# A change to a kernel

A Trainium2 kernel in raw Bass. Each change is traced through the code before it is run; then its result is given, and at the end why.

## The inputs

The reference program's inputs, by name, type and shape:

~~~text
x: float32 [2, 64, 96, 96]
L0_conv_n1_g: float32 [64]
L0_conv_n1_b: float32 [64]
L0_conv_w3: float32 [64, 1, 3, 3]
L0_conv_b3: float32 [64]
L0_conv_w5: float32 [64, 1, 5, 5]
L0_conv_b5: float32 [64]
L0_conv_w7: float32 [64, 1, 7, 7]
L0_conv_b7: float32 [64]
L0_conv_gate_w: float32 [64, 64]
L0_conv_gate_b: float32 [64]
L0_conv_proj_w: float32 [64, 64]
L0_conv_proj_b: float32 [64]
L0_conv_n2_g: float32 [64]
L0_conv_n2_b: float32 [64]
L0_conv_q_w: float32 [64, 64]
L0_conv_q_b: float32 [64]
L0_conv_k_w: float32 [64, 64]
L0_conv_k_b: float32 [64]
L0_conv_v_w: float32 [64, 64]
L0_conv_v_b: float32 [64]
~~~

## The kernel

This version passes the check below. Parts that the changes do not touch are left out, as marked.

~~~python
from contextlib import ExitStack
import numpy as np
import concourse.bass as bass
from concourse import mybir
F32 = mybir.dt.float32
F16 = mybir.dt.float16
ALU = mybir.AluOpType
ACT = mybir.ActivationFunctionType
AX = mybir.AxisListType
RMAX = bass.bass_isa.ReduceOp.max
B, C, H, W = 2, 64, 96, 96
P = 128
N = H * W
HR = H // 2
NHALF = HR * W
PAD = 3
XR = HR + 2 * PAD
HW_ = W + 2 * PAD
EPS = 1e-5
CH = 512
HCH = CH // 2
NCH = NHALF // CH
NBLK = N // CH
NPAIR = N // (2 * P)
NQT = CH // P
NVIS = NQT * NCH
GP = 4
NG = NPAIR // GP
NSLOT = 8
H_ACT = 4
MX_FROM = 4
MX_STATS = 2 * NCH - MX_FROM
TAPS = 49
STRIPS = 8
SROWS = HR // STRIPS
NTAPPED = 5
AHEAD = 4
ROW_SUMS = 6
RECS = 4
LATE_TAPS, LATE_STRIPS = 7, STRIPS // 2
POOL_UNITS = [(t, s) for t in range(1, TAPS - LATE_TAPS) for s in range(STRIPS)]
EARLY_UNITS = len(POOL_UNITS)
POOL_UNITS += [(t, s) for t in range(TAPS - LATE_TAPS, TAPS) for s in range(LATE_STRIPS, STRIPS)]
DVE_UNITS = [(t, s) for t in range(TAPS - LATE_TAPS, TAPS) for s in range(LATE_STRIPS)]
UNITS = [20] * (NBLK - 1)
UNITS.append(len(POOL_UNITS) - sum(UNITS))
N_PRM = 12 + 9 + 25 + TAPS
GRP = 32
NGRP = P // GRP
PE_ROUNDS = 9
PE_TAPS = NGRP * PE_ROUNDS
DVE_TAPS = TAPS - PE_TAPS
FIRST_ADD = 2
CROWS = 4
BAND = -(-HR * 5 // 9)
CCH = HR // CROWS
QK_TOP = 2.0 ** 14
ONE = 2.0 ** 14
M_ROW = 1.0 / (ONE * 64)
def program(nc, x, per_channel, gate_w, proj_w, q_w, k_w, v_w, out):
    with ExitStack() as ctx:
        def sb(name, shape, dt=F32):
            return ctx.enter_context(nc.sbuf_tensor(name, shape, dt))
        def sem(name):
            return ctx.enter_context(nc.semaphore(name))
        def flat(t):
            return t.rearrange("p a b -> p (a b)")
        x1_dram = nc.dram_tensor("x1_scratch", (B, C, N), F32, kind="Internal").ap()
        ident = sb("ident", [P, P])
        ident16 = sb("ident16", [P, P], F16)
        ones = sb("ones", [P, P])
        prm = sb("prm", [P, N_PRM])
        G1, B1, G2, B2, B3, B5, B7, GB, PB, VB, QB, KB = range(12)
        w3s = prm[:, 12:21]
        w5s = prm[:, 21:46]
        wc = prm[:, 46:95]
        fold = sb("fold", [P, GRP])
        bsum = sb("bsum", [P, 1])
        wT = sb("wT", [P, 5, P])
        WG, WP, WV, WQ, WK = range(5)
        wstat = sb("wstat", [P, 4])
        wmax = sb("wmax", [P, 4])
        xs = sb("xs", [P, XR, W])
        hp = sb("hp", [P, XR, HW_])
        f = sb("f", [P, NHALF])
        x1 = sb("x1", [P, NHALF])
        bn = sb("bn", [P, NCH, 6])
        mv = sb("mv", [P, 2])
# ... lines 89 to 93 left out
        aff_abs = sb("aff_abs", [P, 2])
        bnd = sb("bnd", [P, 10])
        QQ = sb("QQ", [P, 2, NHALF], F16)
        KK = sb("KK", [P, 2, NHALF], F16)
        one16 = sb("one16", [P, P], F16)
        QS = sb("QS", [P, 2, 3, CH], F16)
        QM = sb("QM", [P, 2, CH], F16)
        E = sb("E", [P, NSLOT, 2, CH])
        mxp = sb("mxp", [P, NQT, NCH])
        m4 = sb("m4", [P, NQT])
        negm = sb("negm", [P, NQT, P], F16)
        accA = sb("accA", [P, 2, CH])
        accB = sb("accB", [P, CH])
        accS = sb("accS", [P, CH])
        tapped = sb("tapped", [P, NTAPPED, SROWS * W])
        pva = sb("pva", [P, HCH])
        pvb = sb("pvb", [P, HCH])
        pvt = sb("pvt", [P, HCH])
        rsum = sb("rsum", [P, HCH])
        rec = sb("rec", [P, HCH])
        xst = sb("xst", [P, 2, HCH])
        ot = sb("ot", [P, 2, HCH])
        V = x1[:].rearrange("p (h t c) -> p h t c", h=2, c=C)
        T = E[:, 0:2, :, :].rearrange("p a b c -> p (a b) c")
        gs = E[:, 2:4, :, :].rearrange("p a b c -> p (a b) c")
        wnat = flat(E[:, 3, :, :])[:, 0:5 * P].rearrange("p (a b) -> p a b", a=5)
        diag = flat(KK[:])[:, 0:2 * PE_TAPS * GRP].bitcast(F32).rearrange("p (a b) -> p a b", b=GRP)
        parts = E[:, 4:8, :, :].rearrange("p a b c -> p (a b) c").rearrange("p (s g) c -> p s g c", s=2)
        QH, QL, KH, KL = QQ[:, 0, :], QQ[:, 1, :], KK[:, 0, :], KK[:, 1, :]
        ps = ctx.enter_context(nc.psum_tensor("ps", [P, 8, CH], F32))
        S_BANK, MX_BANK, ACC_BANK, SUM_BANK = 0, 4, 6, 7
        STAT_BANK = 3
        PROJ_BANK = 3
        x_in = flat(xs[:, PAD:PAD + HR, :])
        prm_in = sem("prm_in")
        mat_in = sem("mat_in")
        x_ready = [sem("x_ready0"), sem("x_ready1")]
        const_ready = sem("const_ready")
        pool_step = sem("pool_step")
        dve_step = sem("dve_step")
        wc_ready = sem("wc_ready")
        diag_ready = sem("diag_ready")
        wt_ps = sem("wt_ps")
        wt_ready = sem("wt_ready")
        wmax_ready = sem("wmax_ready")
        wstat_ready = sem("wstat_ready")
        bn_done = sem("bn_done")
        m4_done = sem("m4_done")
        norm_done = sem("norm_done")
        st_in = sem("st_in")
        st_ps = sem("st_ps")
        var_ready = sem("var_ready")
        root_ready = sem("root_ready")
        aff_ready = sem("aff_ready")
        hp_zero = sem("hp_zero")
        hp_act = sem("hp_act")
        hp_dve = sem("hp_dve")
        cps_ready = sem("cps_ready")
        cps_out = sem("cps_out")
        fold_ready = sem("fold_ready")
        parts_ready = sem("parts_ready")
        folded = sem("folded")
        gate_ready = sem("gate_ready")
        sig_ready = sem("sig_ready")
        fg_ready = sem("fg_ready")
        proj_ready = sem("proj_ready")
        x1_ready = sem("x1_ready")
        x1_stored = sem("x1_stored")
        x1_maxed = sem("x1_maxed")
        h_act = sem("h_act")
        h_dve = sem("h_dve")
        hmax_ready = sem("hmax_ready")
        hmax_all = sem("hmax_all")
        scale_ready = sem("scale_ready")
        qk_ps = sem("qk_ps")
        t_ready = sem("t_ready")
        hi_ready = sem("hi_ready")
        lo_ready = sem("lo_ready")
        qs_in = [sem("qs_in0"), sem("qs_in1")]
        qm_in = [sem("qm_in0"), sem("qm_in1")]
        f_filled = sem("f_filled")
        tap_made = sem("tap_made")
        tap_added = sem("tap_added")
        late_added = sem("late_added")
        v_ps = sem("v_ps")
        v_out = sem("v_out")
        mx_ready = sem("mx_ready")
        mx_free = sem("mx_free")
        nm_ready = sem("nm_ready")
        mb_ready = sem("mb_ready")
# ... lines 184 to 199 left out
        MAT_LOADS = [(w, i, h) for w, i in ((gate_w, WG), (proj_w, WP), (v_w, WV), (q_w, WQ), (k_w, WK))
                     for h in (0, 1)]
        QK_CHUNKS = [(0, 0)] + [(1, c) for c in range(NCH)] + [(0, c) for c in range(1, NCH)]
        def taps(t):
            dy, dx = divmod(t, 7)
            return dy, dx
        def window(t, r0, rows):
            dy, dx = taps(t)
            return hp[:, r0 + dy:r0 + dy + rows, dx:dx + W]
        def blk(b, j):
            return NBLK * b + j
        def slot_of(par, p):
            return (NPAIR * par + p) % NSLOT
        def units_of(j, p):
            first = sum(UNITS[:j])
            return range(first + UNITS[j] * (p - 2) // (NPAIR - 2), first + UNITS[j] * (p - 1) // (NPAIR - 2))
        def strip_of(s):
            return f[:, s * SROWS * W:(s + 1) * SROWS * W]
        def pair0(b, j):
            return NPAIR * blk(b, j)
        block = ctx.enter_context(nc.Block())
        @block.sync
        def _(sp):
            def load_x(b):
                for band, (lo, hi) in enumerate(((0, PAD + BAND), (PAD + BAND, XR))):
                    for h in (0, 1):
                        a, z = max(lo, PAD * (1 - h)), min(hi, XR - PAD * h)
                        r = a - PAD + HR * h
                        sp.dma_start(xs[C * h:C * h + C, a:z, :], x[b, :, r:r + z - a, :]).then_inc(x_ready[band], 16)
# ... lines 229 to 233 left out
            for w, i, h in MAT_LOADS:
                sp.dma_start(wnat[C * h:C * h + C, i, C * h:C * h + C], w[:, :]).then_inc(mat_in, 16)
            def stage_queries(at, half):
                for part, of in ((0, QH), (1, QL)):
                    for h in (0, 1):
                        sp.dma_start(QS[C * h:C * h + C, half, part, :], of[C * half:C * half + C, bass.ds(at, CH)]
                                     ).then_inc(qs_in[half], 16)
            def stage_max_queries(at, half):
                for h in (0, 1):
                    sp.dma_start(QM[C * h:C * h + C, half, :], QH[C * half:C * half + C, bass.ds(at, CH)]
                                 ).then_inc(qm_in[half], 16)
            def first_queries(b):
                sp.wait_ge(hi_ready, 2 * NCH * b + 1)
                stage_max_queries(0, 0)
                stage_max_queries(0, 1)
                sp.wait_ge(lo_ready, 2 * NCH * b + 1)
                stage_queries(0, 0)
            def pixels(at, half, h):
                return bass.ds(at + half * NHALF + h * HCH, HCH)
            def attend(b, i, par, store, queries=True, max_queries=True):
                n = blk(b, 2 * i + par)
                here, after, before = i * CH, (i + 1) * CH, (i - 1) * CH
# ... lines 256 to 269 left out
                if store:
                    store_out(b, i - 1, before, par)
            def store_out(b, i, at, par):
                sp.wait_ge(o_ready, blk(b, 2 * i + par) + 2)
                for h in (0, 1):
                    sp.dma_start(out[b, :, pixels(at, par, h)], ot[C * h:C * h + C, par, :]
                                 ).then_inc(o_stored[par], 16)
            for b in range(B):
# ... lines 278 to 280 left out
                for h in (0, 1):
                    sp.dma_start(x1_dram[b, :, h * NHALF:(h + 1) * NHALF], x1[C * h:C * h + C, :]).then_inc(x1_stored, 16)
                first_queries(b)
                sp.wait_ge(x1_stored, 32 * (b + 1))
# ... lines 285 to 298 left out
        def _(pool):
            nc.gpsimd.memset(ident[:], 0.0).then_inc(pool_step, 1)
            nc.gpsimd.memset(ones[:], 1.0).then_inc(const_ready, 1)
            nc.gpsimd.memset(flat(wnat), 0.0).then_inc(const_ready, 1)
            pool.wait_ge(pool_step, 1)
            nc.gpsimd.affine_select(out=ident[:], in_=ident[:], compare_op=ALU.not_equal, fill=1.0, base=0,
                                    pattern=[[-1, P]], channel_multiplier=1).then_inc(const_ready, 1)
            nc.gpsimd.memset(flat(hp[:]), 0.0).then_inc(hp_zero, 1)
            nc.gpsimd.memset(one16[:], ONE).then_inc(const_ready, 1)
            nc.gpsimd.sem_inc(adda_free, NSLOT)
# ... lines 309 to 315 left out
            def add_a(n, p):
                e = E[:, slot_of(n % 2, p), 0, :]
                pool.wait_ge(e_ready, NPAIR * n + p + 2)
                pool.wait_ge(adda_free, NSLOT + NPAIR * n + p)
                nc.gpsimd.tensor_tensor(accA[:, n % 2, :], accA[:, n % 2, :], e, ALU.add).then_inc(adda_free, 1)
            def first_a(n):
                pool.wait_ge(e_ready, NPAIR * n + 3)
                nc.gpsimd.tensor_tensor(accA[:, n % 2, :], E[:, slot_of(n % 2, 0), 0, :], E[:, slot_of(n % 2, 1), 0, :],
                                        ALU.add).then_inc(adda_free, 2)
            def add_tap(u):
                pool.wait_ge(tap_made, u + 1)
                if u >= STRIPS:
                    pool.wait_ge(tap_added, u + 1 - LATE_STRIPS)
                to = strip_of(POOL_UNITS[u][1])
                nc.gpsimd.tensor_tensor(to, to, tapped[:, u % NTAPPED, :], ALU.add).then_inc(tap_added, 1)
            def total(n):
                pool.wait_ge(adda_free, NSLOT + NPAIR * (n + 1))
                pool.wait_ge(accb_out, n + 1)
                if n:
                    pool.wait_ge(rs_ready, n)
                nc.gpsimd.tensor_tensor(accS[:], accA[:, n % 2, :], accB[:], ALU.add).then_inc(sum_ready, 1)
            def attend(b, j):
                n = blk(b, j)
# ... lines 339 to 341 left out
                for p in range(2, NPAIR):
# ... lines 343 to 346 left out
                    elif j and p == 12:
                        pool.wait_ge(acc_free, 4 * n)
                        if n > 1:
                            pool.wait_ge(o_ready, n)
                        nc.gpsimd.tensor_tensor(pvt[:], pva[:], pvb[:], ALU.add).then_inc(pv_summed, 1)
                    elif j and p == 26:
                        pool.wait_ge(rec_ready, RECS * n)
                        pool.wait_ge(pv_summed, n)
                        nc.gpsimd.tensor_tensor(pvt[:], pvt[:], rec[:], ALU.mult).then_inc(norm_done, 1)
            for b in range(B):
                for c in range(NCH):
                    pool.wait_ge(sig_ready, NCH * b + c + 1)
                    at = f[:, c * CH:(c + 1) * CH]
                    nc.gpsimd.tensor_tensor(at, at, gs[:, c % 3, :], ALU.mult).then_inc(fg_ready, 1)
                pool.wait_ge(hmax_ready, b + 1)
                nc.gpsimd.partition_all_reduce(bnd[:, 1:2], bnd[:, 0:1], P, RMAX).then_inc(hmax_all, 1)
# ... lines 363 to 375 left out
        def _(act):
            act.sem_inc(e_ready, 1)
            def exponentials(n, p):
                m = NPAIR * n + p
                buf = p % 2
                act.wait_ge(s_ready, m + 1)
                act.wait_ge(pv_free, m + 1)
                act.wait_ge(adda_free, m + 1)
                act.wait_ge(addb_free, m + 1)
                nc.scalar.activation(flat(E[:, slot_of(n % 2, p), :, :]),
                                     flat(ps[:, S_BANK + 2 * buf:S_BANK + 2 * buf + 2, :]),
                                     ACT.Exp, scale=bnd[:, 6:7]).then_inc(e_ready, 1)
            def move_pv(n):
                act.wait_ge(pv_free, NSLOT + NPAIR * (n + 1))
                if n:
                    act.wait_ge(pv_summed, n)
                for k, to in enumerate((pva, pvb)):
                    for h in (0, 1):
                        nc.scalar.activation(to[C * h:C * h + C, :], ps[C * k:C * k + C, ACC_BANK, h * HCH:(h + 1) * HCH],
                                             ACT.Copy).then_inc(acc_free, 1)
            def copy_row_sums(n, bank):
                act.wait_ge(rs_ready, n + 1)
                if n:
                    act.wait_ge(rec_ready, RECS * n)
                nc.scalar.activation(rsum[:], ps[:, bank, 0:HCH], ACT.Copy).then_inc(rs_copied, 1)
            def widen_maxima(n):
                act.wait_ge(m4_done, n + 1)
                if n:
                    act.wait_ge(mb_ready, n)
                nc.scalar.activation(negm[:], m4[:].unsqueeze(2).to_broadcast([P, NQT, P]), ACT.Copy, scale=-M_ROW
                                     ).then_inc(nm_ready, 1)
            def place_maxima(n):
                act.wait_ge(mb_ready, n + 1)
                nc.scalar.activation(QS[:, n % 2, 2, :], ps[:, S_BANK, :], ACT.Copy).then_inc(m_ready, 1)
            def make_tap(u):
                t, s = POOL_UNITS[u]
                if u >= NTAPPED:
                    act.wait_ge(tap_added, u + 1 - NTAPPED)
                nc.scalar.activation(tapped[:, u % NTAPPED, :].rearrange("p (y x) -> p y x", x=W),
                                     window(t, s * SROWS, SROWS), ACT.Copy, scale=wc[:, t:t + 1]).then_inc(tap_made, 1)
            def attend(b, j):
                n = blk(b, j)
                for p in range(NPAIR):
                    exponentials(n, p)
                    if p == 1 and j:
                        move_pv(n - 1)
                    if p == ROW_SUMS + 3 and j:
                        copy_row_sums(n - 1, S_BANK)
                    if p == NPAIR - 3 and j + 1 < NBLK:
                        widen_maxima(n + 1)
                    if p == NPAIR - 1 and j + 1 < NBLK:
                        place_maxima(n + 1)
                    if b + 1 < B and p >= 2:
                        for u in units_of(j, p):
                            make_tap(u)
            act.wait_ge(wt_ps, 1)
            nc.scalar.activation(flat(wT[:, 0:4, :]), ps[:, 4, :], ACT.Copy)
            nc.scalar.activation(wT[:, 4, :], ps[:, 5, 0:P], ACT.Copy).then_inc(wt_ready, 1)
            def root(n):
                act.wait_ge(var_ready, n + 1)
                nc.scalar.activation(var[:, 1:2], var[:, 0:1], ACT.Sqrt).then_inc(root_ready, 1)
            def pad_half(b, h):
                act.wait_ge(aff_ready, 2 * b + 1)
                rows, ch = ((PAD, XR), (0, HR + PAD))[h], slice(C * h, C * h + C)
                nc.scalar.activation(hp[ch, rows[0]:rows[1], PAD:PAD + W], xs[ch, rows[0]:rows[1], :], ACT.Identity,
                                     bias=aff[ch, 1:2], scale=aff[ch, 0:1]).then_inc(hp_act, 1)
            root(0)
            act.wait_ge(hp_zero, 1)
            pad_half(0, 0)
            act.wait_ge(hp_act, 1)
            act.wait_ge(hp_dve, 1)
            for c in range(CCH):
                act.wait_ge(cps_ready, c + 1)
                if c >= 2:
                    act.wait_ge(folded, c - 1)
                for r in range(NGRP):
                    a = nc.scalar.activation(parts[:, c % 2, r, 0:CROWS * W], ps[:, NGRP * (c % 2) + r, 0:CROWS * W],
                                             ACT.Copy)
                a.then_inc(parts_ready, 1)
            for b in range(B):
                if b:
                    act.wait_ge(adda_free, NSLOT + pair0(b, 0))
                    act.wait_ge(addb_free, NSLOT + pair0(b, 0))
                for c in range(NCH):
                    n = NCH * b + c
                    act.wait_ge(gate_ready, n + 1)
                    if c >= 3:
                        act.wait_ge(fg_ready, n - 2)
                    nc.scalar.activation(gs[:, c % 3, :], ps[:, c % 3, :], ACT.Sigmoid,
                                         bias=prm[:, GB:GB + 1]).then_inc(sig_ready, 1)
                root(2 * b + 1)
                act.wait_ge(aff_ready, 2 * b + 2)
                nc.scalar.activation(f[:, 0:H_ACT * CH], x1[:, 0:H_ACT * CH], ACT.Identity, bias=aff[:, 3:4],
                                     scale=aff[:, 2:3]).then_inc(h_act, 1)
                act.wait_ge(scale_ready, b + 1)
                for c, (which, chunk) in enumerate(QK_CHUNKS):
                    n = 2 * NCH * b + c
                    by, plus = bnd[:, 4 + which:5 + which], bnd[:, 7 + which:8 + which]
                    act.wait_ge(qk_ps, n + 1)
                    if n >= 4:
                        act.wait_ge(lo_ready, n - 3)
                    nc.scalar.activation(T[:, c % 4, :], ps[:, c % 3, :], ACT.Identity,
                                         bias=plus, scale=by).then_inc(t_ready, 1)
                    nc.scalar.activation((QH, KH)[which][:, chunk * CH:(chunk + 1) * CH], ps[:, c % 3, :], ACT.Identity,
                                         bias=plus, scale=by).then_inc(hi_ready, 1)
                if b + 1 < B:
                    root(2 * (b + 1))
                act.wait_ge(x1_stored, 32 * (b + 1))
                for g in range(NCH):
                    act.wait_ge(v_ps, NCH * b + g + 1)
                    for h in (0, 1):
                        a = nc.scalar.activation(V[:, h, NQT * g:NQT * g + NQT, :], ps[:, ACC_BANK + g % 2, :].rearrange(
                            "p (t h c) -> p h t c", t=NQT, h=2)[:, h], ACT.Copy)
                    a.then_inc(v_out, 1)
                    if b + 1 < B and g in (2, 5):
                        pad_half(b + 1, g // 3)
                if b + 1 < B:
                    act.wait_ge(v_ps, NCH * (b + 1))
                    act.wait_ge(hp_act, 2 * b + 3)
                    nc.scalar.activation(f[:].rearrange("p (y x) -> p y x", x=W), window(0, 0, HR), ACT.Identity,
                                         bias=bsum[:], scale=wc[:, 0:1]).then_inc(f_filled, 1)
                widen_maxima(blk(b, 0))
# ... lines 498 to 503 left out
        def _(dve):
            steps = [0]
            def chain(ins):
                steps[0] += 1
                ins.then_inc(dve_step, 1)
                dve.wait_ge(dve_step, steps[0])
# ... lines 510 to 513 left out
            nc.vector.tensor_copy(ident16[:], ident[:]).then_inc(const_ready, 1)
            nc.vector.tensor_reduce(fold[:], ident[:].rearrange("p (g i) -> p i g", g=NGRP), AX.X, ALU.add
                                    ).then_inc(fold_ready, 1)
            def joint_kernel():
                dve.wait_ge(prm_in, 16)
                for k, src in ((5, w5s), (3, w3s)):
                    o = (7 - k) // 2
                    mid = wc.rearrange("p (y x) -> p y x", x=7)[:, o:o + k, o:o + k]
                    chain(nc.vector.tensor_tensor(mid, mid, src.rearrange("p (y x) -> p y x", x=k), ALU.add))
                chain(nc.vector.tensor_tensor(bsum[:], prm[:, B3:B3 + 1], prm[:, B5:B5 + 1], ALU.add))
                nc.vector.tensor_tensor(bsum[:], bsum[:], prm[:, B7:B7 + 1], ALU.add).then_inc(wc_ready, 1)
            def weight_norms():
                dve.wait_ge(mat_in, 16 * len(MAT_LOADS))
                for k in (0, 1):
                    nc.vector.tensor_reduce(wstat[:, k:k + 1], wnat[:, WQ + k, :], AX.X, ALU.add,
                                            apply_absolute_value=True)
                    last = nc.vector.tensor_reduce(wstat[:, 2 + k:3 + k], prm[:, QB + k:QB + k + 1], AX.X, ALU.max,
                                                   apply_absolute_value=True)
                last.then_inc(wstat_ready, 1)
            def norm(b, second, gamma, beta, col):
# ... lines 534 to 540 left out
                chain(nc.vector.scalar_tensor_tensor(out=tot[:, 1:2], in0=ps[:, STAT_BANK, 2:3], scalar=1.0 / P,
                                                     in1=tot[:, 1:2], op0=ALU.mult, op1=ALU.add))
                nc.vector.tensor_scalar(var[:, 0:1], tot[:, 1:2], EPS, None, ALU.add).then_inc(var_ready, 1)
                dve.wait_ge(root_ready, 2 * b + second + 1)
                chain(nc.vector.reciprocal(tot[:, 1:2], var[:, 1:2]))
# ... lines 546 to 553 left out
            def reduce_max(m, v):
                if v == 0 and m:
                    dve.wait_ge(m4_done, m // NVIS)
                dve.wait_ge(mx_ready, m + 1)
                nc.vector.reduce_max(flat(mxp[:])[:, v:v + 1], flat(ps[:, MX_BANK:MX_BANK + 2, :]), AX.X).then_inc(mx_free, 1)
            def maxima(n):
                dve.wait_ge(mx_free, 1 + NVIS * (n + 1))
                if n:
                    dve.wait_ge(nm_ready, n)
                nc.vector.reduce_max(m4[:], mxp[:], AX.X).then_inc(m4_done, 1)
            def add_b(n, p):
                e = E[:, slot_of(n % 2, p), 1, :]
                dve.wait_ge(e_ready, NPAIR * n + p + 2)
                if p == 0:
                    nc.vector.tensor_copy(ps[:, SUM_BANK, :], e).then_inc(addb_free, 1)
                else:
                    dve.wait_ge(addb_free, NSLOT + NPAIR * n + p)
                    nc.vector.tensor_tensor(ps[:, SUM_BANK, :], ps[:, SUM_BANK, :], e, ALU.add).then_inc(addb_free, 1)
            def sums_out(n):
                dve.wait_ge(addb_free, NSLOT + NPAIR * (n + 1))
                if n:
                    dve.wait_ge(sum_ready, n)
                nc.vector.tensor_copy(accB[:], ps[:, SUM_BANK, :]).then_inc(accb_out, 1)
                dve.wait_ge(accb_out, n + 1)
            def reciprocals(n, k):
                dve.wait_ge(rs_copied, n + 1)
                if n:
                    dve.wait_ge(norm_done, n)
                at = slice(k * HCH // RECS, (k + 1) * HCH // RECS)
                nc.vector.reciprocal(rec[:, at], rsum[:, at]).then_inc(rec_ready, 1)
            def sum_pv(n):
                dve.wait_ge(acc_free, 4 * (n + 1))
                dve.wait_ge(o_ready, n + 1)
                nc.vector.tensor_tensor(pvt[:], pva[:], pvb[:], ALU.add).then_inc(pv_summed, 1)
            def normalize(n):
                dve.wait_ge(rec_ready, RECS * (n + 1))
                dve.wait_ge(pv_summed, n + 1)
                nc.vector.tensor_tensor(pvt[:], pvt[:], rec[:], ALU.mult).then_inc(norm_done, 1)
            def write_out(b, j):
                n = blk(b, j)
                done = (b * (NBLK // 2) + j // 2) * 32
                dve.wait_ge(norm_done, n + 1)
                dve.wait_ge(xst_ready[j % 2], done + 32)
                dve.wait_ge(o_stored[j % 2], done + 32)
                nc.vector.scalar_tensor_tensor(out=ot[:, j % 2, :], in0=pvt[:], scalar=prm[:, VB:VB + 1],
                                               in1=xst[:, j % 2, :], op0=ALU.add, op1=ALU.add).then_inc(o_ready, 1)
            def late_tap(k):
                t, s = DVE_UNITS[k]
                dve.wait_ge(tap_added, EARLY_UNITS)
                if k:
                    dve.wait_ge(late_added, k)
                at = strip_of(s).rearrange("p (y x) -> p y x", x=W)
                nc.vector.scalar_tensor_tensor(out=at, in0=window(t, s * SROWS, SROWS), scalar=wc[:, t:t + 1], in1=at,
                                               op0=ALU.mult, op1=ALU.add).then_inc(late_added, 1)
            def attend(b, j):
                n = blk(b, j)
                add_b(n, 0)
                for p in range(NPAIR):
# ... lines 612 to 621 left out
                    if p + 1 < NPAIR:
                        add_b(n, p + 1)
                    if j == 0 and p < NPAIR - AHEAD and p % 8 == 7:
                        reduce_max(NVIS * (n + 1) + p + p // 8 + 1, p + p // 8 + 1)
                    if p == NPAIR - AHEAD - 1 and j + 1 < NBLK:
                        maxima(n + 1)
                    if j:
                        if p in (11, 14, 17, 20):
                            reciprocals(n - 1, (p - 11) // 3)
                        if p == 13 and b + 1 < B:
                            sum_pv(n - 1)
                        if p == 23 and b + 1 < B:
                            normalize(n - 1)
                        if p == 30:
                            write_out(b, j - 1)
                    if b + 1 < B and j == NBLK - 1:
                        for k in range(len(DVE_UNITS) * p // NPAIR, len(DVE_UNITS) * (p + 1) // NPAIR):
                            late_tap(k)
                sums_out(n)
            def x_stats(b, c):
                if c == 0:
                    dve.wait_ge(x_ready[0], 32 * (b + 1))
                if (c + 1) * CH > BAND * W >= c * CH:
                    dve.wait_ge(x_ready[1], 32 * (b + 1))
                nc.vector.bn_stats(bn[:, c, :], x_in[:, c * CH:(c + 1) * CH]).then_inc(bn_done, 1)
            def pad():
                norm(0, 0, G1, B1, 0)
                dve.wait_ge(aff_ready, 1)
                dve.wait_ge(hp_zero, 1)
                nc.vector.tensor_scalar(hp[C:P, 0:HR + PAD, PAD:PAD + W], xs[C:P, 0:HR + PAD, :], aff[C:P, 0:1],
                                        aff[C:P, 1:2], ALU.mult, ALU.add).then_inc(hp_dve, 1)
                dve.wait_ge(hp_act, 1)
                dve.wait_ge(hp_dve, 1)
            def add_chunk(c):
                dve.wait_ge(folded, c + 1)
                at = f[:, c * CROWS * W:(c + 1) * CROWS * W]
                nc.vector.tensor_tensor(at, at, ps[:, NGRP * (c % 2), 0:CROWS * W], ALU.add).then_inc(cps_out, 1)
                dve.wait_ge(cps_out, c + 1)
            for c in range(NCH):
                x_stats(0, c)
                if c == 0:
                    joint_kernel()
                    weight_norms()
            pad()
            for b in range(B):
                if b == 0:
                    f3 = f[:].rearrange("p (y x) -> p y x", x=W)
                    chain(nc.vector.tensor_scalar(f3, window(0, 0, HR), wc[:, 0:1], bsum[:], ALU.mult, ALU.add))
                    added = 0
                    for t in range(1, DVE_TAPS):
                        chain(nc.vector.scalar_tensor_tensor(out=f3, in0=window(t, 0, HR), scalar=wc[:, t:t + 1],
                                                             in1=f3, op0=ALU.mult, op1=ALU.add))
                        if t >= FIRST_ADD:
                            add_chunk(added)
                            added += 1
                    while added < CCH:
                        add_chunk(added)
                        added += 1
                def x1_stats(c):
                    dve.wait_ge(x1_ready, NCH * b + c + 1)
                    at = x1[:, c * CH:(c + 1) * CH]
                    nc.vector.bn_stats(bn[:, c, :], at).then_inc(bn_done, 1)
                    nc.vector.tensor_reduce(x1_max[:, c:c + 1], at, AX.X, ALU.max,
                                            apply_absolute_value=True).then_inc(x1_maxed, 1)
                for c in range(NCH):
                    n = NCH * b + c
                    dve.wait_ge(proj_ready, n + 1)
                    at = x1[:, c * CH:(c + 1) * CH]
                    nc.vector.scalar_tensor_tensor(out=at, in0=ps[:, PROJ_BANK + c % 2, :], scalar=prm[:, PB:PB + 1],
                                                   in1=x_in[:, c * CH:(c + 1) * CH], op0=ALU.add,
                                                   op1=ALU.add).then_inc(x1_ready, 1)
                    if c:
                        x1_stats(c - 1)
                x1_stats(NCH - 1)
                norm(b, 1, G2, B2, 2)
                dve.wait_ge(x1_maxed, NCH * (b + 1))
                dve.wait_ge(aff_ready, 2 * b + 2)
                chain(nc.vector.tensor_reduce(bnd[:, 0:1], x1_max[:], AX.X, ALU.max))
                chain(nc.vector.tensor_reduce(aff_abs[:], aff[:, 2:4].unsqueeze(2), AX.X, ALU.max,
                                              apply_absolute_value=True))
                nc.vector.scalar_tensor_tensor(out=bnd[:, 0:1], in0=bnd[:, 0:1], scalar=aff_abs[:, 0:1],
                                               in1=aff_abs[:, 1:2], op0=ALU.mult, op1=ALU.add).then_inc(hmax_ready, 1)
                nc.vector.tensor_scalar(f[:, H_ACT * CH:], x1[:, H_ACT * CH:], aff[:, 2:3], aff[:, 3:4], ALU.mult,
                                        ALU.add).then_inc(h_dve, 1)
                dve.wait_ge(hmax_all, b + 1)
                dve.wait_ge(wmax_ready, 1)
                chain(nc.vector.scalar_tensor_tensor(out=bnd[:, 2:4], in0=wmax[:, 0:2], scalar=bnd[:, 1:2],
                                                     in1=wmax[:, 2:4], op0=ALU.mult, op1=ALU.add))
                chain(nc.vector.tensor_scalar(bnd[:, 2:4], bnd[:, 2:4], 1e-12, 1.0 / QK_TOP, ALU.max, ALU.mult))
                chain(nc.vector.reciprocal(bnd[:, 4:6], bnd[:, 2:4]))
# ... lines 712 to 717 left out
                for c in range(NVIS):
                    kc, qt = divmod(c, NQT)
                    if b + 1 < B and c == MX_STATS:
                        norm(b + 1, 0, G1, B1, 0)
                    reduce_max(NVIS * blk(b, 0) + c, NCH * qt + kc)
# ... lines 723 to 730 left out
                write_out(b, NBLK - 1)
        @block.tensor
        def _(pe):
            pe.sem_inc(pv_free, NSLOT)
            pe.wait_ge(const_ready, 5)
            def transpose_weights():
                pe.wait_ge(mat_in, 16 * len(MAT_LOADS))
                for i in range(5):
                    a = nc.tensor.transpose(ps[:, 4 + i // 4, (i % 4) * P:(i % 4 + 1) * P], wnat[:, i, :], ident[:])
                a.then_inc(wt_ps, 1)
            def stats(n):
                pe.wait_ge(st_in, n + 1)
                nc.tensor.matmul(ps[:, STAT_BANK, 0:2], ones[:], mv[:], start=True, stop=True).then_inc(st_ps, 1)
                pe.wait_ge(st_in, n + 2)
                nc.tensor.matmul(ps[:, STAT_BANK, 2:3], ones[:], dev[:, 1:2], start=True, stop=True).then_inc(st_ps, 1)
            def scores(par, p, peers):
                if peers is not None:
                    pe.wait_ge(e_ready, peers + 1)
                keys = slice(p * P, (p + 1) * P)
                for k, (of, part) in enumerate(((KH[:, keys], 0), (KL[:, keys], 0), (KH[:, keys], 1), (one16[:], 2))):
                    for t in (0, 1):
                        rows = slice(C * t, C * t + C)
                        a = nc.tensor.matmul(ps[:, S_BANK + 2 * (p % 2) + t, :], of[rows], QS[rows, par, part, :],
                                             start=(k == 0), stop=(k == 3))
                a.then_inc(s_ready, 1)
            def weigh(par, p, n):
                pe.wait_ge(e_ready, n + 2)
                for t in (0, 1):
                    a = nc.tensor.matmul(ps[C * t:C * t + C, ACC_BANK, :], V[:, t, p, :], E[:, slot_of(par, p), t, :],
                                         start=(p == 0), stop=(p == NPAIR - 1), skip_group_check=True)
                a.then_inc(pv_free, 1)
            def max_scores(half, qt, kc, m):
                pe.wait_ge(mx_free, m + 1)
                for t in (0, 1):
                    rows = slice(C * t, C * t + C)
                    a = nc.tensor.matmul(ps[:, MX_BANK + t, :], QM[rows, half, qt * P:(qt + 1) * P],
                                         KH[rows, kc * CH:(kc + 1) * CH], start=True, stop=True)
                a.then_inc(mx_ready, 1)
            def spread_maxima(n):
                pe.wait_ge(nm_ready, n + 1)
                for q in range(NQT):
                    for h in (0, 1):
                        a = nc.tensor.matmul(ps[C * h:C * h + C, S_BANK, q * P:(q + 1) * P], negm[:, q, 0:C], ident16[:],
                                             start=True, stop=True)
                a.then_inc(mb_ready, 1)
            def row_sums(n, bank):
                pe.wait_ge(sum_ready, n + 1)
                for h in (0, 1):
                    a = nc.tensor.matmul(ps[C * h:C * h + C, bank, 0:HCH], ones[:, 0:C],
                                         accS[:, h * HCH:(h + 1) * HCH], start=True, stop=True)
                a.then_inc(rs_ready, 1)
            def attend(b, i, par, first=False, looks=2):
# ... lines 783 to 788 left out
                def visit(p):
                    if p < NPAIR - AHEAD:
                        if looks:
                            v = p + (p // 8 if first else AHEAD)
                            max_scores(1 - par, v // NCH, v % NCH, NVIS * (n + 1) + v)
                    elif looks == 2:
                        v = p - (NPAIR - AHEAD)
                        max_scores(par, v // NCH, v % NCH, NVIS * (n + 2) + v)
                for p in range(0, NPAIR, 2):
                    if p == 0 and looks:
                        pe.wait_ge(qm_in[1 - par], max_staged)
                    if p == NPAIR - AHEAD and looks == 2:
                        pe.wait_ge(qm_in[par], ahead_staged)
                    visit(p)
                    if p + 2 < NPAIR:
                        if p == ROW_SUMS + 2 and not first:
                            pe.wait_ge(rs_copied, n)
                        scores(par, p + 2, n0 + p + 1)
# ... lines 807 to 809 left out
                        pe.wait_ge(qs_in[1 - par], staged)
                        scores(1 - par, 0, n0 + p + 1)
                        scores(1 - par, 1, n0 + p + 2)
                    visit(p + 1)
                    if p == 0 and not first:
                        pe.wait_ge(acc_free, 4 * n)
                    weigh(par, p, n0 + p)
                    if p == ROW_SUMS and not first:
                        pe.wait_ge(e_ready, n0 + p + 4)
                        row_sums(n - 1, S_BANK)
                    if p == NPAIR - 4 and looks:
                        pe.wait_ge(e_ready, n0 + p + 4)
                        spread_maxima(n + 1)
                    if first and looks and p < NPAIR - AHEAD and p % 8 == 6:
                        v = p + 1 + p // 8 + 1
                        max_scores(1 - par, v // NCH, v % NCH, NVIS * (n + 1) + v)
                    weigh(par, p + 1, n0 + p + 1)
            transpose_weights()
            stats(0)
            pe.wait_ge(diag_ready, 1)
            pe.wait_ge(wt_ready, 1)
            pe.wait_ge(hp_act, 1)
            pe.wait_ge(hp_dve, 1)
            def tap_sums(c):
                if c >= 2:
                    pe.wait_ge(cps_out, c - 1)
                for k in range(PE_ROUNDS):
                    for r in range(NGRP):
                        rows = slice(GRP * r, GRP * r + GRP)
                        for g in range(NGRP):
                            t = NGRP * k + g
                            a = nc.tensor.matmul(
                                ps[GRP * g:GRP * g + GRP, NGRP * (c % 2) + r, 0:CROWS * W].rearrange("p (y x) -> p y x", x=W),
                                diag[rows, t, :], window(DVE_TAPS + t, c * CROWS, CROWS)[rows],
                                start=(k == 0), stop=(k == PE_ROUNDS - 1), tile_position=(GRP * r, GRP * g))
                a.then_inc(cps_ready, 1)
            def fold_sums(c):
                pe.wait_ge(parts_ready, c + 1)
                for r in range(NGRP):
                    a = nc.tensor.matmul(ps[GRP * r:GRP * r + GRP, NGRP * (c % 2), 0:CROWS * W], fold[:],
                                         parts[:, c % 2, r, 0:CROWS * W], start=True, stop=True, tile_position=(0, GRP * r))
                a.then_inc(folded, 1)
            for c in range(CCH):
                tap_sums(c)
                if c:
                    fold_sums(c - 1)
            fold_sums(CCH - 1)
            for b in range(B):
                if b:
                    pe.wait_ge(e_ready, pair0(b, 0) + 1)
                def gate(c):
                    n = NCH * b + c
                    if b == 0:
                        pe.wait_ge(cps_out, CCH)
                    if c >= 3:
                        pe.wait_ge(sig_ready, n - 2)
                    nc.tensor.matmul(ps[:, c % 3, :], wT[:, WG, :], f[:, c * CH:(c + 1) * CH], start=True,
                                     stop=True).then_inc(gate_ready, 1)
                if b:
                    pe.wait_ge(tap_added, len(POOL_UNITS))
                    pe.wait_ge(late_added, len(DVE_UNITS))
                gate(0)
                gate(1)
                if b:
                    row_sums(blk(b, 0) - 1, MX_BANK + 1)
                for c in range(NCH):
                    n = NCH * b + c
                    if c + 2 < NCH:
                        gate(c + 2)
                    pe.wait_ge(fg_ready, n + 1)
                    if c >= 2:
                        pe.wait_ge(x1_ready, n - 1)
                    nc.tensor.matmul(ps[:, PROJ_BANK + c % 2, :], wT[:, WP, :], f[:, c * CH:(c + 1) * CH], start=True,
                                     stop=True).then_inc(proj_ready, 1)
                stats(4 * b + 2)
                pe.wait_ge(h_act, b + 1)
                def block0_maxima(c):
                    kc, qt = divmod(c, NQT)
                    if c == 0:
                        pe.wait_ge(o_ready, NBLK * b + 1)
                        pe.wait_ge(qm_in[0], 32 * (NCH * b + 1))
                    if qt == 0:
                        pe.wait_ge(hi_ready, 2 * NCH * b + kc + 2)
                    max_scores(0, qt, kc, NVIS * blk(b, 0) + c)
                done = 0
                for c, (which, chunk) in enumerate(QK_CHUNKS):
# ... lines 896 to 898 left out
                    if c >= 3:
                        pe.wait_ge(hi_ready, n - 2)
                    nc.tensor.matmul(ps[:, c % 3, :], wT[:, WQ + which, :], f[:, chunk * CH:(chunk + 1) * CH], start=True,
                                     stop=True).then_inc(qk_ps, 1)
                    if c >= MX_FROM:
                        block0_maxima(done)
# ... lines 905 to 909 left out
                for g in range(NCH):
                    if g >= 2:
                        pe.wait_ge(v_out, NCH * b + g - 1)
                    for q in range(max(each, NQT)):
                        if q < each and done < NVIS:
                            block0_maxima(done)
                            done += 1
                        if q < NQT:
                            t = NQT * g + q
                            a = nc.tensor.matmul(ps[:, ACC_BANK + g % 2, q * P:(q + 1) * P],
                                                 f[:, t * P:(t + 1) * P], wT[:, WV, :], start=True, stop=True)
                            if q == NQT - 1:
                                a.then_inc(v_ps, 1)
# ... lines 923 to 939 left out
def kernel(**inputs):
# ... lines 941 to 944 left out
    both = ("n1_g", "n1_b", "n2_g", "n2_b", "b3", "b5", "b7", "gate_b", "proj_b", "v_b", "q_b", "k_b")
    columns = [np.tile(raw[n], 2)[:, None] for n in both]
    columns += [np.tile(raw[n].reshape(C, -1), (2, 1)) for n in ("w3", "w5", "w7")]
# ... lines 948 to 950 left out
    for name, a in given.items():
        arrays[f"in_{name}"] = a = np.ascontiguousarray(a)
        args.append(nc.dram_tensor(f"in_{name}", a.shape, mybir.dt.from_np(a.dtype), kind="ExternalInput").ap())
    out = nc.dram_tensor("out", (B, C, N), F32, kind="ExternalOutput").ap()
# ... lines 955 to 958 left out
~~~

## The check

Each version is built for the chip and then run in the instruction-level simulator with its race detector on. The run must end, and the outputs must be finite and agree with the reference within bounds. A version can fail by a data race, a semaphore race, a deadlock, NaN or inf, wrong values, a read of memory that it has not written, or a refusal by the build. The simulator fills memory that was never written with NaN and refuses most reads of bytes that still belong to an earlier tile. The race detector takes semaphore waits and drains, with what follows from them, as order. Queue order serves between TensorE's matmuls and transposes, except in the row-tile case below; on another engine it does not order a compute instruction's write after an earlier compute instruction's read, whatever the distance. It also counts as data races, when nothing orders them, two engines on one PSUM bank and 32-partition quadrant, reads included; two matmuls from different row tiles of one tiling mode into one bank and quadrant; and two Pool instructions in which different Q7 cores both read or both write the same 16 partitions, the cores being counted from each operand's start partition. A wait on an engine's compute instruction covers its earlier compute instructions. Most reads of SBUF or PSUM bytes last written under another tensor's name are refused, padding included.

## Change 1, to the kernel above

~~~diff
--- before.py
+++ after.py
@@ -47,13 +47,13 @@
 N_PRM = 12 + 9 + 25 + TAPS
 GRP = 32
 NGRP = P // GRP
-PE_ROUNDS = 9
+PE_ROUNDS = 8
 PE_TAPS = NGRP * PE_ROUNDS
 DVE_TAPS = TAPS - PE_TAPS
-FIRST_ADD = 2
-CROWS = 4
+CROWS = [5] * 8 + [4] * 2
+CROW0 = [sum(CROWS[:c]) for c in range(len(CROWS) + 1)]
 BAND = -(-HR * 5 // 9)
-CCH = HR // CROWS
+CCH = len(CROWS)
 QK_TOP = 2.0 ** 14
 ONE = 2.0 ** 14
 M_ROW = 1.0 / (ONE * 64)
@@ -118,7 +118,7 @@
         gs = E[:, 2:4, :, :].rearrange("p a b c -> p (a b) c")
         wnat = flat(E[:, 3, :, :])[:, 0:5 * P].rearrange("p (a b) -> p a b", a=5)
         diag = flat(KK[:])[:, 0:2 * PE_TAPS * GRP].bitcast(F32).rearrange("p (a b) -> p a b", b=GRP)
-        parts = E[:, 4:8, :, :].rearrange("p a b c -> p (a b) c").rearrange("p (s g) c -> p s g c", s=2)
+        parts = flat(QQ[:]).bitcast(F32)[:, 0:2 * NGRP * CH].rearrange("p (s g c) -> p s g c", s=2, g=NGRP)
         QH, QL, KH, KL = QQ[:, 0, :], QQ[:, 1, :], KK[:, 0, :], KK[:, 1, :]
         ps = ctx.enter_context(nc.psum_tensor("ps", [P, 8, CH], F32))
         S_BANK, MX_BANK, ACC_BANK, SUM_BANK = 0, 4, 6, 7
@@ -153,6 +153,7 @@
         fold_ready = sem("fold_ready")
         parts_ready = sem("parts_ready")
         folded = sem("folded")
+        f_added = sem("f_added")
         gate_ready = sem("gate_ready")
         sig_ready = sem("sig_ready")
         fg_ready = sem("fg_ready")
@@ -444,14 +445,21 @@
             pad_half(0, 0)
             act.wait_ge(hp_act, 1)
             act.wait_ge(hp_dve, 1)
+            def take_folded(c):
+                act.wait_ge(folded, c + 1)
+                nc.scalar.activation(x1[:, CROW0[c] * W:CROW0[c + 1] * W], ps[:, NGRP * (c % 2), 0:CROWS[c] * W], ACT.Copy
+                                     ).then_inc(cps_out, 1)
             for c in range(CCH):
                 act.wait_ge(cps_ready, c + 1)
+                n = CROWS[c] * W
                 if c >= 2:
                     act.wait_ge(folded, c - 1)
                 for r in range(NGRP):
-                    a = nc.scalar.activation(parts[:, c % 2, r, 0:CROWS * W], ps[:, NGRP * (c % 2) + r, 0:CROWS * W],
-                                             ACT.Copy)
+                    a = nc.scalar.activation(parts[:, c % 2, r, 0:n], ps[:, NGRP * (c % 2) + r, 0:n], ACT.Copy)
                 a.then_inc(parts_ready, 1)
+                if c:
+                    take_folded(c - 1)
+            take_folded(CCH - 1)
             for b in range(B):
                 if b:
                     act.wait_ge(adda_free, NSLOT + pair0(b, 0))
@@ -653,10 +661,9 @@
                 dve.wait_ge(hp_act, 1)
                 dve.wait_ge(hp_dve, 1)
             def add_chunk(c):
-                dve.wait_ge(folded, c + 1)
-                at = f[:, c * CROWS * W:(c + 1) * CROWS * W]
-                nc.vector.tensor_tensor(at, at, ps[:, NGRP * (c % 2), 0:CROWS * W], ALU.add).then_inc(cps_out, 1)
                 dve.wait_ge(cps_out, c + 1)
+                at = slice(CROW0[c] * W, CROW0[c + 1] * W)
+                nc.vector.tensor_tensor(f[:, at], f[:, at], x1[:, at], ALU.add).then_inc(f_added, 1)
             for c in range(NCH):
                 x_stats(0, c)
                 if c == 0:
@@ -667,16 +674,11 @@
                 if b == 0:
                     f3 = f[:].rearrange("p (y x) -> p y x", x=W)
                     chain(nc.vector.tensor_scalar(f3, window(0, 0, HR), wc[:, 0:1], bsum[:], ALU.mult, ALU.add))
-                    added = 0
                     for t in range(1, DVE_TAPS):
                         chain(nc.vector.scalar_tensor_tensor(out=f3, in0=window(t, 0, HR), scalar=wc[:, t:t + 1],
                                                              in1=f3, op0=ALU.mult, op1=ALU.add))
-                        if t >= FIRST_ADD:
-                            add_chunk(added)
-                            added += 1
-                    while added < CCH:
-                        add_chunk(added)
-                        added += 1
+                    for c in range(CCH):
+                        add_chunk(c)
                 def x1_stats(c):
                     dve.wait_ge(x1_ready, NCH * b + c + 1)
                     at = x1[:, c * CH:(c + 1) * CH]
@@ -834,33 +836,36 @@
                 if c >= 2:
                     pe.wait_ge(cps_out, c - 1)
                 for k in range(PE_ROUNDS):
+                    if c and k == PE_ROUNDS // 2:
+                        fold_sums(c - 1)
                     for r in range(NGRP):
                         rows = slice(GRP * r, GRP * r + GRP)
                         for g in range(NGRP):
                             t = NGRP * k + g
                             a = nc.tensor.matmul(
-                                ps[GRP * g:GRP * g + GRP, NGRP * (c % 2) + r, 0:CROWS * W].rearrange("p (y x) -> p y x", x=W),
-                                diag[rows, t, :], window(DVE_TAPS + t, c * CROWS, CROWS)[rows],
+                                ps[GRP * g:GRP * g + GRP, NGRP * (c % 2) + r, 0:CROWS[c] * W].rearrange(
+                                    "p (y x) -> p y x", x=W),
+                                diag[rows, t, :], window(DVE_TAPS + t, CROW0[c], CROWS[c])[rows],
                                 start=(k == 0), stop=(k == PE_ROUNDS - 1), tile_position=(GRP * r, GRP * g))
                 a.then_inc(cps_ready, 1)
             def fold_sums(c):
                 pe.wait_ge(parts_ready, c + 1)
                 for r in range(NGRP):
-                    a = nc.tensor.matmul(ps[GRP * r:GRP * r + GRP, NGRP * (c % 2), 0:CROWS * W], fold[:],
-                                         parts[:, c % 2, r, 0:CROWS * W], start=True, stop=True, tile_position=(0, GRP * r))
+                    a = nc.tensor.matmul(ps[GRP * r:GRP * r + GRP, NGRP * (c % 2), 0:CROWS[c] * W], fold[:],
+                                         parts[:, c % 2, r, 0:CROWS[c] * W], start=True, stop=True,
+                                         tile_position=(0, GRP * r))
                 a.then_inc(folded, 1)
             for c in range(CCH):
                 tap_sums(c)
-                if c:
-                    fold_sums(c - 1)
             fold_sums(CCH - 1)
+            pe.wait_ge(cps_out, CCH)
             for b in range(B):
                 if b:
                     pe.wait_ge(e_ready, pair0(b, 0) + 1)
                 def gate(c):
                     n = NCH * b + c
                     if b == 0:
-                        pe.wait_ge(cps_out, CCH)
+                        pe.wait_ge(f_added, next(k for k in range(CCH + 1) if CROW0[k] * W >= (c + 1) * CH))
                     if c >= 3:
                         pe.wait_ge(sig_ready, n - 2)
                     nc.tensor.matmul(ps[:, c % 3, :], wT[:, WG, :], f[:, c * CH:(c + 1) * CH], start=True,
~~~

### Trace

1. The diff, hunk by hunk.
 - Constants: `PE_ROUNDS` goes from 9 to 8, so `PE_TAPS` = 32 and `DVE_TAPS` = 17. `CROWS` becomes a list of ten heights, `CROW0` holds its prefix sums, `CCH` = 10, and `FIRST_ADD` goes.
 - `parts` moves from `E[:, 4:8]` to an fp32 view of `QQ`.
 - New semaphore `f_added`.
 - ACT: new `take_folded`, copying the folded bank into `x1` and incrementing `cps_out`. The parts copies get a width `n`.
 - DVE: `add_chunk` adds from `x1` instead of PSUM and increments `f_added`. All adds come after the taps.
 - PE: `fold_sums(c - 1)` moves into the middle of `tap_sums(c)`. There is one `cps_out` wait before the batches, and `gate` waits on `f_added`.

2. Shapes. 8*5 + 2*4 = 48 = `HR`, and `CROW0` runs 0, 5, ..., 40, 44, 48. A five-row chunk is 480 fp32 = 1920 bytes. The Trainium skill's PSUM page limits one matmul output to one 2 KiB bank, 512 fp32, so it fits. The last window starts at row 44, plus dy up to 6, plus 4 rows: 54 = `XR`. Taps: DVE does 0 and 1..16, PE does 17 + (0..31) = 17..48. All 49 are covered once. `diag` now spans 2*32*32 = 2048 of the 9216 halves in `KK`. The code filling it is left out; the printed view and the PE index `t` both follow `PE_TAPS`.

3. The `parts` view. `flat(QQ[:])` has 9216 fp16 = 4608 fp32 per partition; 2*4*512 = 4096 are taken. `"p (s g c) -> p s g c"` with s=2, g=4 gives c=512, and the bitcast width is even. Who writes before the first read? ACT's parts copy writes 0:n of each slot and `fold_sums` reads 0:`CROWS[c]*W`, the same width, under the name `QQ`. For c=8 and 9 the width is 384 on both sides, so no leftover columns are read.

4. Can the later `QH`/`QL` writes strike a live `parts`? ACT writes `QH` only after `take_folded(9)`, which waits `folded` >= 10, so every fold has read its operands. The line writing `QL` is left out; its inputs `T` and `QH` come from ACT after that same wait. The fp16 reads of `QH` follow fresh fp16 writes of those columns.

5. Slot reuse in `parts`. At c=2 ACT waits `folded` >= 1, so fold 0 has read slot 0. At c=9 it waits 8, so fold 7 has read slot 1. Ordered.

6. Does the new interleaving deadlock?
 - Trip 0: PE runs taps 0 with no fold, `cps_ready` = 1; ACT copies parts 0, `parts_ready` = 1.
 - Trip 1: PE taps 1, rounds 0..3, fold 0 waits `parts_ready` >= 1, `folded` = 1, rounds 4..7, `cps_ready` = 2. ACT copies parts 1, then `take_folded(0)` waits `folded` >= 1, `cps_out` = 1.
 - Trip 2: PE waits `cps_out` >= 1; met by the previous step.
 - Trip 5: PE waits `cps_out` >= 4, from `take_folded(3)`, which ACT reaches after parts 4 (`cps_ready` 5) with `folded` >= 4 given in the middle of taps 4.
 - Last: taps 9 wait `cps_out` >= 8, fold 8 inside, then fold 9 waits `parts_ready` >= 10. ACT copies parts 9, takes 8, then takes 9 on `folded` >= 10. `cps_out` reaches 10 and PE passes.
 No wait points forward. `fold_sums` is defined after `tap_sums` but before the first call.

7. PSUM banks. Taps c use banks 4*(c%2)+r; fold c-1 writes bank 4*((c-1)%2), in the other half. Does fold c-1 meet ACT's reads of that half? It waits `parts_ready` >= c, after all four copies. Do taps c+1 meet `take_folded(c-1)` in that bank? They wait `cps_out` >= c, which is that copy's own increment. While ACT copies parts c from half c%2, PE can be only at the end of taps c, waiting to start c+1, or (c=9) at fold 9, which waits for the copies. DVE no longer touches PSUM here.

8. The open accumulation groups. Folding between rounds 3 and 4 issues `start=True` in bank 0 or 4. On the PSUM page of the Trainium skill, such a matmul clears bits over its own bank and written quadrants only. The sixteen open tap groups occupy the other four banks, so their bits survive. No group is open in the fold's bank, since taps c-1 ended at k=7.

9. Row tiles. In taps, row tile r writes only bank 4*(c%2)+r and column tile g only quadrant g, so no two row tiles share a bank and quadrant. The fold is a K=128 tile at (0, 32r). Its neighbours in the same bank are taps c-1 and c+1, both separated from it by semaphores through ACT. It closes on `parts_ready` and `cps_out`.

10. `x1` as staging. ACT writes columns `CROW0[c]*W` to `CROW0[c+1]*W`; `add_chunk(c)` waits `cps_out` >= c+1 and reads exactly those. No printed code uses `x1` earlier. Both operands are SBUF fp32 at full partitions, legal on both engines.

11. Later DVE overwrites `x1[:, c*CH:(c+1)*CH]`. Is the earlier DVE read of it finished? Queue order does not give this. The chain: the write waits `proj_ready`; that matmul waits `fg_ready`; Pool waits `sig_ready`; ACT waits `gate_ready`; `gate(c)` waits `f_added` until `CROW0[k]*W >= (c+1)*CH`. For c=0, k=2 (960 >= 512), covering adds 0 and 1. For c=4, 2560 needs k=6 (2880). For c=8, 4608 needs k=10 exactly, inside `range(11)`. Every add reading the overwritten columns is included, so the order holds.

12. `f`. The taps are chained, the last included, before `add_chunk(0)`. The adds write disjoint columns, so no wait is needed among them. PE reads after `f_added`; Pool multiplies columns 0:512 after `sig_ready`, beyond adds 0 and 1. Add 2 touches 960 onward, disjoint from chunk 0.

13. Removed waits. The old `dve.wait_ge(cps_out, c + 1)` after each add is replaced by waiting for ACT before it. The old gate wait guarded banks as well; `pe.wait_ge(cps_out, CCH)` before the batches keeps ACT's reads of banks 0 and 4 ahead of gate and projection writes. `cps_out` has one producer, ACT; `f_added` has one, DVE; both only rise.

14. Other lifetimes. KH overwrites `diag` on ACT after `cps_ready` >= 10, so PE has finished with it. `hp` for batch 1 is rewritten by ACT after the batch 1 `aff_ready`, later than DVE's taps and PE's windows. `E[:, 4:8]` has its first writer in `exponentials`, full slots, before any read. ACT's `n` is passed as a parameter to its helpers, so the assignment shadows nothing harmful.

15. Weighing. The riskiest new access is `x1` as staging, rewritten later by the engine that read it; `gate`'s `f_added` wait closes it through the projection chain. The second, the fold amid open tap groups, closes on disjoint banks. No printed line gives a fault; the remaining doubt is the left-out `diag` fill. The forecast is a pass.

Verdict before the run: it passes the check (chance of passing: 90 in 100).

### Result

The version passed the check.

## Why change 1 passed

A near version failed with a data race:

~~~text
PsumBankConflict: PSUM bank conflict (core 0): PE WRITE(ps) and the earlier Activation READ(ps) both use PSUM bank 0, partitions 0-31, and nothing orders them: the earlier instruction is Activation instruction #53 and engine PE is only synchronized with Activation instructions through #52.
Prior Instruction I-5738 : ACT Activation wait:S[folded]>=9 out=[dt.float32@x1_set+3840:[[4608, 128], [1, 384]]] in=[dt.float32@ps_set:[[4096, 128], [1, 384]], 0, 1, 0] func=ActivationFunctionType.Copy  update:S[cps_out]++1
[cut]
~~~

From that version to this one:

~~~diff
--- before.py
+++ after.py
@@ -859,4 +859,5 @@
                 tap_sums(c)
             fold_sums(CCH - 1)
+            pe.wait_ge(cps_out, CCH)
             for b in range(B):
                 if b:
~~~

The place easiest to break is the hand-over from the tap batches to `gate`. Before the change `pe.wait_ge(cps_out, CCH)` covered both the data and the banks. Now `gate(0)` waits `f_added` >= 2 only, which implies adds 0 and 1 and so `cps_out` >= 2, while `take_folded(8)` may still read bank 0 and `take_folded(9)` bank 4. `gate(0)` writes bank 0; the first write to bank 4 after the batches is `proj` for c=1 (`PROJ_BANK + c % 2`), which `fg_ready` already puts after a sigmoid that follows `take_folded(9)` on ACT, so bank 0 is the exposed one. The kept line `pe.wait_ge(cps_out, CCH)` before the batches waits for all ten ACT copies.

The near version lacks just that line. Its message names an ACT copy waiting `S[folded]>=9` with output at `x1_set+3840`: 40 rows * 96 = 3840, so `take_folded(8)`, 384 columns, bank 0. PE knows ACT through #52, likely the last parts 9 copy, which `fold_sums(9)` waits for; #53 follows it on ACT. The PE writer is cut off; likely `gate(0)`.

The rule, that two engines on one bank and quadrant need an order, reads included, is in the check, the message and the Trainium skill's PSUM page, which calls it a hardware error. Inside the batches, `parts_ready` and `cps_out` order the same bank halves.

The trace in hindsight. Step 13 decided it: it names `pe.wait_ge(cps_out, CCH)` as what keeps ACT's reads of banks 0 and 4 ahead of gate and projection writes.

Step 7 is false in "PE can be only at the end of taps c": for c=0, `if c >= 2` gives taps 1 no wait, so PE may run taps 1 in banks 4 to 7 while ACT copies banks 0 to 3. The banks differ, so its conclusion stands.

Steps 2 and 4 rested partly on left-out lines, the `diag` fill and the `QL` write; the pass settles both doubts for the simulator.

To carry over. When a semaphore wait that also guarded PSUM banks is replaced by a finer data wait, check separately that every other engine's last read of each bank is ordered before the next matmul into it.
